# A change to a kernel

A Trainium2 kernel in raw Bass. Each change is traced through the code before it is run; then its result is given, and at the end why.

## The inputs

From the reference program:

~~~python
kernel_name = 'mk_prb_d1_jaxref_r4_0c0792'
~~~

The reference program's inputs, by name, type and shape:

~~~text
L0_attn_x: float32 [8, 512, 256]
L0_attn_Wq: float32 [256, 1024]
L0_attn_Wk: float32 [256, 256]
L0_attn_Wv: float32 [256, 256]
L0_attn_Wo: float32 [1024, 256]
L0_ffn_w_router: float32 [256]
L0_ffn_W1: float32 [256, 1024]
L0_ffn_b1: float32 [1024]
L0_ffn_W2: float32 [1024, 256]
L0_ffn_b2: float32 [256]
~~~

## The kernel

This version passes the check below. Parts that the changes do not touch are left out, as marked.

~~~python
import math
from contextlib import ExitStack
import numpy as np
import concourse.bass as bass
import concourse.mybir as mybir
F32 = mybir.dt.float32
F32R = mybir.dt.float32r
BF16 = mybir.dt.bfloat16
ALU = mybir.AluOpType
ACT = mybir.ActivationFunctionType
AX = mybir.AxisListType
P = 128
B, L, D = 8, 512, 256
H, KV, HD = 16, 4, 64
HALF = HD // 2
G = H // KV
F = 1024
TT = L // P
DK = D // P
FC = F // P
SEL = L // 2
RT = SEL // P
STEPS = B * KV
EPS = 1e-5
# ... lines 25 to 31 stand in the diff
        return ctx.enter_context(nc.psum_tensor(name, [P, 512], F32))
    def sem(name):
        return ctx.enter_context(nc.semaphore(name))
# ... lines 35 to 42 stand in the diff
    xh, xl = sb("xh", [P, 2, TT, D], F32R), sb("xl", [P, 2, TT, D], F32R)
    xTh, xTl = sb("xTh", [P, 2, DK, L], F32R), sb("xTl", [P, 2, DK, L], F32R)
    stats, both, mean = sb("stats", [P, 2, TT, 6]), sb("both", [P, 3, TT, 2]), sb("mean", [P, 2, TT])
    vare, rstd = sb("vare", [P, 2, TT]), sb("rstd", [P, 2, TT])
    score, th, wt = sb("score", [P, 2, TT]), sb("th", [P, 2, TT]), sb("wt", [P, 2, TT])
    prod = sb("prod", [P, TT, D], BF16)
    srow, cmp = sb("srow", [P, L]), sb("cmp", [P, 2, L], BF16)
    rk, rank = sb("rk", [P, 2, 2, TT]), sb("rank", [P, 2, TT])
    Gm, GT = sb("Gm", [P, 2, TT, SEL], F32R), sb("GT", [P, 2, RT, L], F32R)
# ... lines 52 to 67 stand in the diff
    score_done, srow_mm, srow_done = sem("score_done"), sem("srow_mm"), sem("srow_done")
    th_done, wt_done = sem("th_done"), sem("wt_done")
    cmp_done, rank_done, rrow_mm = sem("cmp_done"), sem("rank_done"), sem("rrow_mm")
    g_done, gt_done = sem("g_done"), sem("gt_done")
    sel_mm, sel_done, h_mm, gelu_done = sem("sel_mm"), sem("sel_done"), sem("h_mm"), sem("gelu_done")
# ... lines 73 to 153 stand in the diff
                    if past(b, 1):
                        act.wait_ge(h_mm, FC // 2 * b)
                    act.activation(dst[:], bank_sel[part][:], ACT.Copy).then_inc(sel_done, 1)
            if f is not None:
                act.wait_ge(xn_done, TT * (f + 1))
                if past(f, 2):
                    act.wait_ge(sel_mm, 2 * (f - 1))
                act.activation(xh[:, par], xn[:, par], ACT.Copy).then_inc(xh_done, 1)
                for k in range(DK):
                    act.wait_ge(xt_mm, DK * f + k + 1)
                    if past(f, 2):
                        act.wait_ge(xt_out, 32 * (f - 1))
                    act.activation(xTh[:, par, k], bank_xt[k][:], ACT.Copy).then_inc(xth_done, 1)
            if b is not None:
                for c2 in range(FC // 2 + 1):
                    if c2 < FC // 2:
                        act.wait_ge(h_mm, FC // 2 * b + c2 + 1)
                        if past(b, 1):
                            act.wait_ge(gl_done, FC // 2 * (b - 1) + c2 + 1)
                        for c in (2 * c2, 2 * c2 + 1):
                            act.activation(g[:, c], bank_h[c2 % 2][:, (c % 2) * SEL:(c % 2 + 1) * SEL],
                                           ACT.Gelu_apprx_tanh, bias=bias1[:, c:c + 1]).then_inc(gelu_done, 1)
                    if c2 > 0:
                        act.wait_ge(gelu_done, FC * b + 2 * c2)
                        if past(b, 1):
                            act.wait_ge(y_mm, RT * b)
                        act.activation(gh[:, 2 * c2 - 2:2 * c2], g[:, 2 * c2 - 2:2 * c2], ACT.Copy).then_inc(gh_done, 1)
            if f is not None:
                act.wait_ge(srow_mm, f + 1)
                if past(f, 1):
                    act.wait_ge(cmp_done, 2 * TT * f)
                act.activation(srow[:], bank_row[:], ACT.Copy).then_inc(srow_done, 1)
                act.wait_ge(score_done, TT * (f + 1))
                if past(f, 2):
# ... lines 188 to 272 stand in the diff
                    dve.wait_ge(sel_mm, 2 * (f - 1))
# ... lines 274 to 282 stand in the diff
                    dve.wait_ge(scat_mm, TT * (f - 1))
                for r in range(RT):
                    dve.tensor_scalar(GT[:, par, r], bank_row[:], iotac[:, r:r + 1], None,
                                      ALU.is_equal).then_inc(gt_done, 1)
            if b is not None:
                back = 1 - par
                dve.wait_ge(res_done, b + 1)
                dve.wait_ge(wt_done, b + 1)
                if past(b, 1):
                    dve.wait_ge(rs_out, 16 * b)
                for t in range(TT):
                    dve.wait_ge(scat_mm, TT * b + 2 * (t // 2) + 2)
# ... lines 295 to 307 stand in the diff
                if past(b, 1):
                    pe.wait_ge(rs_done, TT * b)
                for part, src in enumerate((xh, xl)):
                    for k in range(DK):
                        for t in range(TT):
                            last = pe.matmul(bank_sel[part][:, k * SEL:(k + 1) * SEL],
# ... lines 314 to 361 stand in the diff
                pe.wait_ge(srow_done, f + 1)
                for t in range(TT):
                    last = pe.transpose(bank_row[:, t * P:(t + 1) * P],
# ... lines 365 to 383 stand in the diff
        return ctx.enter_context(nc.psum_tensor("a_" + name, shape, F32))
    def sem(name):
        return ctx.enter_context(nc.semaphore("a_" + name))
# ... lines 387 to 398 stand in the diff
    qs, ks = sb("qs", [P, 4, L], F32R), sb("ks", [P, 4, L], F32R)
    q1, q2 = sb("q1", [P, KV, G, L], F32R), sb("q2", [P, 2, G, L], F32R)
    k1, k2 = sb("k1", [P, KV, L], F32R), sb("k2", [P, KV, L], F32R)
    vs, v = sb("vs", [P, TT, KV * HD]), sb("v", [P, KV, TT, HD])
# ... lines 403 to 412 left out
    w_in, w_hi, w_lo, c_in = sem("w_in"), sem("w_hi"), sem("w_lo"), sem("c_in")
    rows_set, mem_set = sem("rows_set"), sem("mem_set")
# ... lines 415 to 442 left out
    def batches(eng, body):
        body(0)
        with eng.Fori(1, B - 1) as b:
            body(b)
        body(B - 1)
    def max_unit(b, g, u):
        ahead = g + (1 if u < UNITS // 2 else 2)
# ... lines 450 to 460 stand in the diff
        def load_xt(b):
            sp.dma_start(xT[:].rearrange("p a k l -> p a (k l)").bitcast(F32),
                         dram["xt"][b].rearrange("a p k l -> p a (k l)").bitcast(F32)).then_inc(xt_in, 16)
        def load_acc(b):
            sp.dma_start(acc[:], dram["res"][b].rearrange("(t p) d -> p t d", p=P)).then_inc(acc_in, 16)
        def store_out(b):
            sp.wait_ge(acc_done, 2 * TT * (b + 1))
            sp.dma_start(dram["out"][b].rearrange("(t p) d -> p t d", p=P), acc[:]).then_inc(out_done, 16)
# ... lines 469 to 488 left out
        def place_k(f, g, r):
# ... lines 490 to 493 left out
            hi, lo = ks[j * HD:(j + 1) * HD, n], ks[j * HD:(j + 1) * HD, 2 + n]
# ... lines 495 to 501 left out
        def place_q2(f, slot, r):
# ... lines 503 to 506 left out
            for part in range(2):
                for j in range(2):
                    sp.dma_start(heads[part * HD:(part + 1) * HD, :, j].bitcast(F32),
                                 qs[j * HD:(j + 1) * HD, 2 * part:2 * part + 2].bitcast(F32)).then_inc(q2_in[slot], 16)
        def place_max(f, g):
            for row, src, ready in ((ROW_MAX, nmh, neg_hi), (ROW_MAX + 1, nml, neg_lo)):
                sp.wait_ge(ready, f + 1)
# ... lines 514 to 529 stand in the diff
        place_q1(0, 0, 1)
        place_q2(0, 0, 1)
# ... lines 532 to 573 left out
    def _(pool):
# ... lines 575 to 614 left out
        batches(pool, body)
        output_lo(2 * STEPS - 2, OT - 2)
# ... lines 617 to 628 stand in the diff
        for g in range(KV):
            act.activation(q1[ROW_SLOPE:ROW_MAX, g],
                           slopes[ROW_SLOPE:ROW_MAX, g * G:(g + 1) * G].rearrange("p (h o) -> p h o", o=1)
                           .to_broadcast([ROW_MAX - ROW_SLOPE, G, L]), ACT.Copy).then_inc(rows_set, 1)
        def project_queries(r, before):
            for n in range(2):
# ... lines 635 to 637 left out
                act.activation(straight[:, n], bank_f[n][:], ACT.Copy).then_inc(proj_done, 1)
# ... lines 639 to 648 left out
        def queries_hi(r, b, g, n):
            if past(b, 1) or g > 0:
                placed, last = (b, g - 1) if g else (b - 1, KV - 1)
# ... lines 652 to 675 left out
        def output_hi(r, slot, b, g):
# ... lines 677 to 681 left out
            act.activation(oh[:, slot], o[:], ACT.Copy).then_inc(oh_done, 1)
# ... lines 683 to 688 left out
        project_queries(2, 1)
        values(0)
# ... lines 691 to 698 stand in the diff
                queries = not (is_last(b) and g >= 2)
                for u in range(UNITS):
                    n, kt, r = UNITS * s + u, u % TT, 2 * s + u // TT
                    act.wait_ge(score_mm, n + 1)
                    if past(b, 1) or n >= TT:
# ... lines 704 to 710 stand in the diff
                        output_hi(2 * s - 2, (2 * g - 2) % OT, *((b, g - 1) if g else (b - 1, KV - 1)))
                    if g == 1 and u == 3 and not is_last(b):
# ... lines 713 to 732 left out
        output_hi(2 * STEPS - 2, OT - 2, B - 1, KV - 1)
        invert(2 * STEPS - 1)
# ... lines 735 to 749 stand in the diff
            dve.tensor_tensor(halves_swapped, halves_swapped, sin[:], ALU.mult).then_inc(rot_mul, 1)
            dve.wait_ge(rot_mul, 4 * r + 2 * n + 2)
            dve.tensor_tensor(heads, heads, halves_swapped, ALU.add).then_inc(rot_sum, 1)
        def rotate_queries(r, step, n):
            dve.wait_ge(swap_in, SWAP_IN * (step + 1))
# ... lines 755 to 772 left out
        def normalize(r):
            dve.wait_ge(rden_done, r + 1)
            if past(r, 1):
                dve.wait_ge(ol_done, r)
            dve.tensor_tensor(o[:], bank_d[:], rden[:], ALU.mult).then_inc(den_read, 1)
            dve.wait_ge(den_read, r + 1)
            dve.scalar_tensor_tensor(out=o[:], in0=o[:], scalar=-2.0, in1=rden[:], op0=ALU.add,
                                     op1=ALU.mult).then_inc(newton_done, 1)
            dve.wait_ge(newton_done, r + 1)
            dve.wait_ge(raw_done, r + 1)
            dve.scalar_tensor_tensor(out=o[:], in0=o[:], scalar=-1.0, in1=o_raw[:], op0=ALU.mult,
                                     op1=ALU.mult).then_inc(o_done, 1)
        def add_output(b, half, t):
# ... lines 786 to 791 left out
            dve.tensor_tensor(acc[:, t], bank_f[t % 2][:, 0:D], acc[:, t], ALU.add).then_inc(acc_done, 1)
        for n in range(2):
            rotate_keys(0, 0, n)
        for step in range(2):
            for n in range(2):
                rotate_queries(1 + step, step, n)
        for i in range(UNITS):
            maxima(0, 0, i)
# ... lines 800 to 807 stand in the diff
                queries = not (is_last(b) and g >= 2)
                for u in range(UNITS):
# ... lines 810 to 834 left out
    def _(pe):
# ... lines 836 to 897 left out
        def scores(b, g, u):
# ... lines 899 to 904 left out
            for j in range(2):
                h = 2 * (u // TT) + j
                pe.matmul(bank_s[:, j], k1[0:ROWS, g, kt * P:(kt + 1) * P], q1[0:ROWS, g, h], start=True, stop=False)
                last = pe.matmul(bank_s[:, j], k2[:, g, kt * P:(kt + 1) * P], q2[:, g % 2, h], start=False, stop=True)
            last.then_inc(score_mm, 1)
        def weighted_values(b, g, u):
# ... lines 911 to 917 left out
            for j in range(2):
                last = pe.matmul(bank_o[j * HD:(j + 1) * HD], v[:, g, kt], p[:, kt, j], start=(kt == 0), stop=(kt == TT - 1))
            last.then_inc(pv_mm, 1)
        def row_sums(r, transposed):
# ... lines 922 to 924 left out
            if transposed is not None:
                pe.wait_ge(neg_lo, transposed + 1)
# ... lines 927 to 936 stand in the diff
        for half in range(2):
            after_projection(half, 2)
            values(half)
        queries(2, lambda bank: after_values(bank, 0))
        pe.wait_ge(rows_set, 2 * KV)
# ... lines 942 to 957 left out
        def body(b):
            for g in range(KV):
                s = 4 * b + g
                nxt = not is_last(b)
                for u in range(UNITS):
# ... lines 963 to 979 left out
                    if g == 2 and u >= 5:
                        if u < 7:
                            if nxt:
                                after_projection(u - 5, projected_queries(b, 2))
# ... lines 984 to 990 stand in the diff
                        weighted_values(b, g, u - 1)
                    elif past(b, 1) or g > 0:
                        weighted_values(b if g else b - 1, (g - 1) % KV, UNITS - 1)
                    if u == 4 and not (is_last(b) and g == KV - 1):
# ... lines 995 to 997 left out
                    if u == 5:
                        row_sums(2 * s, None if is_last(b) and g == KV - 1 else s + 1)
        batches(pe, body)
        weighted_values(B - 1, KV - 1, UNITS - 1)
        row_sums(2 * STEPS - 1, None)
        for t in range(TT):
            if t < 2:
# ... lines 1005 to 1014 stand in the diff
        return np.ascontiguousarray(w.reshape((k, P) + w.shape[1:]).swapaxes(0, 1).reshape(P, -1))
    angle = (np.arange(L, dtype=np.float32)[:, None]
             * (np.float32(1.0) / np.float32(10000.0) ** (np.arange(0, HD, 2, dtype=np.float32) / np.float32(HD)))[None])
# ... lines 1018 to 1024 stand in the diff
        "Wq": rows(L0_attn_Wq, DK),
        "Wk": rows(L0_attn_Wk, DK),
        "Wv": rows(L0_attn_Wv, DK),
        "Wo": rows(L0_attn_Wo, H * HD // P),
        "W1": rows(L0_ffn_W1, DK),
        "W2": rows(L0_ffn_W2, FC),
        "b1": rows(L0_ffn_b1, FC),
        "b2": np.ascontiguousarray(L0_ffn_b2.reshape(1, D)),
        "router": np.ascontiguousarray(L0_ffn_w_router.reshape(1, D)),
        "cos": np.ascontiguousarray(np.tile(np.cos(angle).T, (4, 1))),
        "sin": np.ascontiguousarray(np.tile(np.concatenate([-np.sin(angle).T, np.sin(angle).T]), (2, 1))),
# ... lines 1036 to 1042 stand in the diff
def kernel(**inputs):
    import concourse.bacc as bacc
    from concourse.bass_utils import run_bass_kernel_spmd
    nc = bacc.Bacc("TRN2", target_bir_lowering=False, num_devices=1)
    arrays = host_arrays(**{name: np.asarray(a) for name, a in inputs.items()})
    dram = {name: nc.dram_tensor("in_" + name, a.shape, mybir.dt.from_np(a.dtype), kind="ExternalInput").ap()
            for name, a in arrays.items()}
    dram["xt"] = nc.dram_tensor("scratch_xt", [B, 2, P, DK, L], F32R).ap()
    dram["res"] = nc.dram_tensor("scratch_res", [B, L, D], F32).ap()
    dram["out"] = nc.dram_tensor("out", [B, L, D], F32, kind="ExternalOutput").ap()
# ... lines 1053 to 1055 left out
~~~

## The check

Each version is built for the chip and then run in the instruction-level simulator with its race detector on. The run must end, and the outputs must be finite and agree with the reference within bounds. A version can fail by a data race, a semaphore race, a deadlock, NaN or inf, wrong values, a read of memory that it has not written, or a refusal by the build. The simulator fills memory that was never written with NaN and refuses most reads of bytes that still belong to an earlier tile.

## Change 1, to the kernel above

~~~diff
--- before.py
+++ after.py
@@ -25,7 +25,18 @@
 ROW_SLOPE, ROW_MAX, ROWS = HD, HD + 2, HD + 4
 def past(b, n):
     return not isinstance(b, int) or b >= n
-def phase_one(nc, dram, ctx):
+class Kept:
+    def __init__(self, nc, ctx):
+        def sb(name, shape, dt=F32):
+            return ctx.enter_context(nc.sbuf_tensor("kept_" + name, shape, dt))
+        self.ident = sb("ident", [P, P])
+        self.cos, self.sin = sb("cos", [P, L]), sb("sin", [P, L])
+        self.Wqh, self.Wql = sb("Wqh", [P, DK, H * HD], F32R), sb("Wql", [P, DK, H * HD], F32R)
+        self.Wkh, self.Wkl = sb("Wkh", [P, DK, KV * HD], F32R), sb("Wkl", [P, DK, KV * HD], F32R)
+        self.Wvh, self.Wvl = sb("Wvh", [P, DK, KV * HD], F32R), sb("Wvl", [P, DK, KV * HD], F32R)
+def flat(w):
+    return w[:].rearrange("p k c -> p (k c)")
+def phase_one(nc, dram, ctx, kept):
     def sb(name, shape, dt=F32):
         return ctx.enter_context(nc.sbuf_tensor(name, shape, dt))
     def ps(name):
@@ -35,8 +46,8 @@
     W1h, W1l = sb("W1h", [P, DK, F], F32R), sb("W1l", [P, DK, F], F32R)
     W2h, W2l = sb("W2h", [P, FC, D], F32R), sb("W2l", [P, FC, D], F32R)
     stage = sb("stage", [P, 2, FC * D])
-    ident, iota = sb("ident", [P, P]), sb("iota", [P, SEL])
-    iotac, earlier = sb("iotac", [P, RT]), sb("earlier", [P, TT, L])
+    ident, iota, iotac = kept.ident, sb("iota", [P, SEL]), sb("iotac", [P, RT])
+    earlier = sb("earlier", [P, (2 * TT - 1) * P])
     router, bias1, bias2 = sb("router", [P, D]), sb("bias1", [P, FC]), sb("bias2", [P, RT, D])
     mhalf = sb("mhalf", [P, TT])
     x, xn, res = (sb(n, [P, 2, TT, D]) for n in ("x", "xn", "res"))
@@ -52,16 +63,19 @@
     xsh, xsl = sb("xsh", [P, DK * SEL], F32R), sb("xsl", [P, DK * SEL], F32R)
     g = sb("g", [P, FC, SEL])
     gh, gl = sb("gh", [P, FC, SEL], F32R), sb("gl", [P, FC, SEL], F32R)
-    y = sb("y", [P, RT * D])
-    yh, yl = sb("yh", [P, RT * D], F32R), sb("yl", [P, RT * D], F32R)
+    y = sb("y", [P, RT, D])
+    yh, yl = sb("yh", [P, RT, D], F32R), sb("yl", [P, RT, D], F32R)
     rs = sb("rs", [P, TT, D])
     bank_xt = [ps("bank_xt0"), ps("bank_xt1")]
     bank_row = ps("bank_row")
     bank_sel = [ps("bank_sel0"), ps("bank_sel1")]
     bank_h = [ps("bank_h0"), ps("bank_h1")]
-    bank_y = ps("bank_y")
-    w_in, c_in, x_in = sem("w_in"), sem("c_in"), sem("x_in")
-    w_hi, w_lo, mh_set = sem("w_hi"), sem("w_lo"), sem("mh_set")
+    bank_y = [ps("bank_y"), bank_h[0]]
+    w_in, c_in, late_in = sem("w_in"), sem("c_in"), sem("late_in")
+    x_in = [sem("x_in0"), sem("x_in1")]
+    attn_in, attn_hi, attn_lo = sem("attn_in"), sem("attn_hi"), sem("attn_lo")
+    w_hi, w_lo, mem_set = sem("w_hi"), sem("w_lo"), sem("mem_set")
+    CONSTANTS = 16 * 5
     bn_done, ag_done, vare_done, rstd_done = sem("bn_done"), sem("ag_done"), sem("vare_done"), sem("rstd_done")
     xn_done, xh_done, xl_done, res_done = sem("xn_done"), sem("xh_done"), sem("xl_done"), sem("res_done")
     xt_mm, xth_done, xtl_done, xt_out = sem("xt_mm"), sem("xth_done"), sem("xtl_done"), sem("xt_out")
@@ -73,81 +87,92 @@
     gh_done, gl_done, y_mm, y_done = sem("gh_done"), sem("gl_done"), sem("y_mm"), sem("y_done")
     yh_done, yl_done, scat_mm, rs_done, rs_out = (
         sem("yh_done"), sem("yl_done"), sem("scat_mm"), sem("rs_done"), sem("rs_out"))
-    def pipeline(eng, step):
-        step(0, None, 0)
-        step(1, 0, 1)
-        with eng.Fori(1, B // 2) as i:
-            step(2 * i, 2 * i - 1, 0)
-            step(2 * i + 1, 2 * i, 1)
-        step(None, B - 1, 0)
+    def pipeline(eng, step, after=None):
+        for i in range(3):
+            step(i, i - 1 if i > 0 else None, i - 2 if i > 1 else None, (i - 1) % 2)
+            if after:
+                after(i)
+        with eng.Fori(1, B // 2 - 1) as i:
+            step(2 * i + 1, 2 * i, 2 * i - 1, 0)
+            step(2 * i + 2, 2 * i + 1, 2 * i, 1)
+        step(B - 1, B - 2, B - 3, 0)
+        step(None, B - 1, B - 2, 1)
+        step(None, None, B - 1, 0)
+    KVW, QW = DK * KV * HD, DK * H * HD
+    ATTENTION = ((kept.Wkh, kept.Wkl, 0, KVW, 1.0, "Wk"), (kept.Wvh, kept.Wvl, KVW, KVW, 1.0, "Wv"),
+                 (kept.Wqh, kept.Wql, FC * D, QW, HD ** -0.5, "Wq"))
+    def staged(n, size):
+        return stage[:].rearrange("p a n -> p (a n)")[:, n:n + size]
     block = ctx.enter_context(nc.Block())
     @block.sync
     def _(sp):
         def load_x(b, par):
             if past(b, 2):
                 sp.wait_ge(res_done, b - 1)
-            sp.dma_start(x[:, par], dram["x"][b].rearrange("(t p) d -> p t d", p=P)).then_inc(x_in, 16)
+            sp.dma_start(x[:, par], dram["x"][b].rearrange("(t p) d -> p t d", p=P)).then_inc(x_in[par], 16)
         load_x(0, 0)
         sp.dma_start(ident[:], dram["ident"]).then_inc(c_in, 16)
         sp.dma_start(router[:], dram["router"].to_broadcast([P, D])).then_inc(c_in, 16)
+        load_x(1, 1)
+        sp.dma_start(stage[:, 0], dram["W1"]).then_inc(w_in, 16)
         sp.dma_start(iota[:], dram["iota"].to_broadcast([P, SEL])).then_inc(c_in, 16)
         sp.dma_start(iotac[:], dram["iotac"]).then_inc(c_in, 16)
-        sp.dma_start(earlier[:], dram["earlier"]).then_inc(c_in, 16)
-        sp.dma_start(bias1[:], dram["b1"]).then_inc(c_in, 16)
+        sp.dma_start(earlier[:, (TT - 1) * P:TT * P], dram["earlier"]).then_inc(c_in, 16)
+        sp.dma_start(stage[:, 1], dram["W2"]).then_inc(w_in, 16)
+        sp.dma_start(bias1[:], dram["b1"]).then_inc(late_in, 16)
         for r in range(RT):
-            sp.dma_start(bias2[:, r], dram["b2"].to_broadcast([P, D])).then_inc(c_in, 16)
-        sp.dma_start(stage[:, 0], dram["W1"]).then_inc(w_in, 16)
-        sp.dma_start(stage[:, 1], dram["W2"]).then_inc(w_in, 16)
-        load_x(1, 1)
-        def step(f, b, par):
+            sp.dma_start(bias2[:, r], dram["b2"].to_broadcast([P, D])).then_inc(late_in, 16)
+        sp.dma_start(kept.cos[:], dram["cos"]).then_inc(late_in, 16)
+        sp.dma_start(kept.sin[:], dram["sin"]).then_inc(late_in, 16)
+        def step(n, f, b, par):
             if f is not None:
+                if not isinstance(f, int) or f + 2 < B:
+                    load_x(f + 2, par)
                 sp.wait_ge(xth_done, DK * (f + 1))
                 sp.wait_ge(xtl_done, DK * (f + 1))
                 sp.dma_start(dram["xt"][f, 0].bitcast(F32), xTh[:, par].bitcast(F32)).then_inc(xt_out, 16)
                 sp.dma_start(dram["xt"][f, 1].bitcast(F32), xTl[:, par].bitcast(F32)).then_inc(xt_out, 16)
             if b is not None:
-                if not isinstance(b, int) or b + 2 < B:
-                    load_x_next(b, 1 - par)
                 sp.wait_ge(rs_done, TT * (b + 1))
                 sp.dma_start(dram["res"][b].rearrange("(t p) d -> p t d", p=P), rs[:]).then_inc(rs_out, 16)
-        def load_x_next(b, par):
-            load_x(b + 2, par)
-        step(0, None, 0)
-        step(1, 0, 1)
-        with sp.Fori(1, B // 2 - 1) as i:
-            step(2 * i, 2 * i - 1, 0)
-            step(2 * i + 1, 2 * i, 1)
-        step(B - 2, B - 3, 0)
-        step(B - 1, B - 2, 1)
-        step(None, B - 1, 0)
+        def attention_weights(i):
+            if i == 1:
+                sp.wait_ge(w_lo, 2)
+                for _, _, n, size, _, name in ATTENTION:
+                    sp.dma_start(staged(n, size), dram[name]).then_inc(attn_in, 16)
+        pipeline(sp, step, attention_weights)
         sp.wait_ge(rs_out, 16 * B)
         sp.wait_ge(xt_out, 2 * 16 * B)
     @block.gpsimd
     def _(pool):
-        pool.memset(mhalf[:], -0.5).then_inc(mh_set, 1)
-        def step(f, b, par):
-            if f is None:
-                return
-            if isinstance(f, int) and f == 0:
-                pool.wait_ge(mh_set, 1)
-            pool.wait_ge(vare_done, f + 1)
-            pool.tensor_tensor(rstd[:, par], vare[:, par], mhalf[:], ALU.pow).then_inc(rstd_done, 1)
-            pool.wait_ge(xn_done, TT * (f + 1))
-            if past(f, 2):
-                pool.wait_ge(rs_done, TT * (f - 1))
-            pool.tensor_tensor(res[:, par], x[:, par], xn[:, par], ALU.add).then_inc(res_done, 1)
-            pool.wait_ge(xh_done, f + 1)
-            if past(f, 2):
-                pool.wait_ge(sel_mm, 2 * (f - 1))
-            pool.tensor_tensor(xl[:, par], xn[:, par], xh[:, par].bitcast(F32), ALU.subtract).then_inc(xl_done, 1)
+        pool.memset(mhalf[:], -0.5).then_inc(mem_set, 1)
+        pool.memset(earlier[:, 0:(TT - 1) * P], 1.0).then_inc(mem_set, 1)
+        pool.memset(earlier[:, TT * P:], 0.0).then_inc(mem_set, 1)
+        def step(n, f, b, par):
+            if f is not None:
+                pool.wait_ge(xn_done, TT * (f + 1))
+                if past(f, 2):
+                    pool.wait_ge(rs_done, TT * (f - 1))
+                pool.tensor_tensor(res[:, par], x[:, par], xn[:, par], ALU.add).then_inc(res_done, 1)
+            if n is not None:
+                if isinstance(n, int) and n == 0:
+                    pool.wait_ge(mem_set, 1)
+                pool.wait_ge(vare_done, n + 1)
+                pool.tensor_tensor(rstd[:, 1 - par], vare[:, 1 - par], mhalf[:], ALU.pow).then_inc(rstd_done, 1)
+            if f is not None:
+                pool.wait_ge(xh_done, f + 1)
+                if past(f, 2):
+                    pool.wait_ge(sel_mm, 2 * (f - 1))
+                pool.tensor_tensor(xl[:, par], xn[:, par], xh[:, par].bitcast(F32), ALU.subtract).then_inc(xl_done, 1)
+            if b is not None:
+                for c2 in range(FC // 2):
+                    pool.wait_ge(gh_done, FC // 2 * b + c2 + 1)
+                    pool.tensor_tensor(gl[:, 2 * c2:2 * c2 + 2], g[:, 2 * c2:2 * c2 + 2],
+                                       gh[:, 2 * c2:2 * c2 + 2].bitcast(F32), ALU.subtract).then_inc(gl_done, 1)
         pipeline(pool, step)
     @block.scalar
     def _(act):
-        act.wait_ge(w_in, 32)
-        act.activation(W1h[:].rearrange("p k n -> p (k n)"), stage[:, 0], ACT.Copy).then_inc(w_hi, 1)
-        act.activation(W2h[:].rearrange("p k n -> p (k n)"), stage[:, 1], ACT.Copy).then_inc(w_hi, 1)
-        act.wait_ge(c_in, 16 * 8)
-        def step(f, b, par):
+        def step(n, f, b, par):
             if b is not None:
                 for part, dst in enumerate((xsh, xsl)):
                     act.wait_ge(sel_mm, 2 * b + part + 1)
@@ -188,85 +213,83 @@
                     act.wait_ge(wt_done, f - 1)
                 act.activation(th[:, par], score[:, par], ACT.Tanh, scale=0.5).then_inc(th_done, 1)
             if b is not None:
-                act.wait_ge(y_done, b + 1)
-                if past(b, 1):
-                    act.wait_ge(scat_mm, TT * b)
-                act.activation(yh[:], y[:], ACT.Copy).then_inc(yh_done, 1)
-        pipeline(act, step)
+                for r in range(RT):
+                    act.wait_ge(y_done, RT * b + r + 1)
+                    if past(b, 1):
+                        act.wait_ge(scat_mm, TT * b)
+                    act.activation(yh[:, r], y[:, r], ACT.Copy).then_inc(yh_done, 1)
+        def weights(i):
+            if i == 1:
+                for n, w in enumerate((W1h, W2h)):
+                    act.wait_ge(w_in, 32)
+                    act.activation(flat(w), stage[:, n], ACT.Copy).then_inc(w_hi, 1)
+            if i == 2:
+                act.wait_ge(attn_in, 3 * 16)
+                for hi, _, at, size, scale, _ in ATTENTION:
+                    act.activation(flat(hi), staged(at, size), ACT.Copy, scale=scale).then_inc(attn_hi, 1)
+        act.wait_ge(late_in, 5 * 16)
+        pipeline(act, step, weights)
     @block.vector
     def _(dve):
-        dve.wait_ge(w_hi, 2)
-        dve.tensor_tensor(W1l[:].rearrange("p k n -> p (k n)"), stage[:, 0],
-                          W1h[:].rearrange("p k n -> p (k n)").bitcast(F32), ALU.subtract).then_inc(w_lo, 1)
-        dve.tensor_tensor(W2l[:].rearrange("p k n -> p (k n)"), stage[:, 1],
-                          W2h[:].rearrange("p k n -> p (k n)").bitcast(F32), ALU.subtract).then_inc(w_lo, 1)
-        dve.wait_ge(c_in, 16 * 8)
-        def step(f, b, par):
+        def statistics(n, slot):
+            dve.wait_ge(x_in[slot], 8 * (n - slot) + 16)
+            for t in range(TT):
+                dve.bn_stats(stats[:, slot, t], x[:, slot, t]).then_inc(bn_done, 1)
+            dve.wait_ge(bn_done, TT * (n + 1))
+            even, odd = stats[:, slot, :, 1:3], stats[:, slot, :, 4:6]
+            dve.tensor_tensor(both[:, 0], even, odd, ALU.add).then_inc(ag_done, 1)
+            dve.tensor_tensor(both[:, 1], even, odd, ALU.subtract).then_inc(ag_done, 1)
+            dve.wait_ge(ag_done, 5 * n + 2)
+            dve.tensor_scalar(mean[:, slot], both[:, 0, :, 0], 0.5, None, ALU.mult).then_inc(ag_done, 1)
+            dve.tensor_scalar(both[:, 2, :, 0], both[:, 0, :, 1], 1.0 / D, EPS, ALU.mult, ALU.add).then_inc(ag_done, 1)
+            dve.scalar_tensor_tensor(out=both[:, 2, :, 1], in0=both[:, 1, :, 0], scalar=0.25, in1=both[:, 1, :, 0],
+                                     op0=ALU.mult, op1=ALU.mult).then_inc(ag_done, 1)
+            dve.wait_ge(ag_done, 5 * (n + 1))
+            dve.tensor_tensor(vare[:, slot], both[:, 2, :, 0], both[:, 2, :, 1], ALU.add).then_inc(vare_done, 1)
+        def normalize(n, slot):
+            dve.wait_ge(rstd_done, n + 1)
+            if past(n, 2):
+                dve.wait_ge(xl_done, n - 1)
+                dve.wait_ge(xt_mm, DK * (n - 1))
+                dve.wait_ge(score_done, TT * (n - 1))
+            for t in range(TT):
+                dve.tensor_scalar(xn[:, slot, t], x[:, slot, t], mean[:, slot, t:t + 1], rstd[:, slot, t:t + 1],
+                                  ALU.subtract, ALU.mult).then_inc(xn_done, 1)
+        def step(n, f, b, par):
             if f is not None:
-                dve.wait_ge(x_in, 16 * (f + 1))
-                for t in range(TT):
-                    dve.bn_stats(stats[:, par, t], x[:, par, t]).then_inc(bn_done, 1)
-                dve.wait_ge(bn_done, TT * (f + 1))
-                even, odd = stats[:, par, :, 1:3], stats[:, par, :, 4:6]
-                dve.tensor_tensor(both[:, 0], even, odd, ALU.add).then_inc(ag_done, 1)
-                dve.tensor_tensor(both[:, 1], even, odd, ALU.subtract).then_inc(ag_done, 1)
-                dve.wait_ge(ag_done, 5 * f + 2)
-                dve.tensor_scalar(mean[:, par], both[:, 0, :, 0], 0.5, None, ALU.mult).then_inc(ag_done, 1)
-                dve.tensor_scalar(both[:, 2, :, 0], both[:, 0, :, 1], 1.0 / D, EPS, ALU.mult, ALU.add).then_inc(ag_done, 1)
-                dve.scalar_tensor_tensor(out=both[:, 2, :, 1], in0=both[:, 1, :, 0], scalar=0.25, in1=both[:, 1, :, 0],
-                                         op0=ALU.mult, op1=ALU.mult).then_inc(ag_done, 1)
-                dve.wait_ge(ag_done, 5 * (f + 1))
-                dve.tensor_tensor(vare[:, par], both[:, 2, :, 0], both[:, 2, :, 1], ALU.add).then_inc(vare_done, 1)
-                dve.wait_ge(rstd_done, f + 1)
-                if past(f, 2):
-                    dve.wait_ge(xl_done, f - 1)
-                    dve.wait_ge(xt_mm, DK * (f - 1))
-                    dve.wait_ge(score_done, TT * (f - 1))
-                for t in range(TT):
-                    dve.tensor_scalar(xn[:, par, t], x[:, par, t], mean[:, par, t:t + 1], rstd[:, par, t:t + 1],
-                                      ALU.subtract, ALU.mult).then_inc(xn_done, 1)
                 dve.wait_ge(xn_done, TT * (f + 1))
                 for t in range(TT):
                     dve.tensor_tensor_reduce(out=prod[:, t], in0=xn[:, par, t], in1=router[:], scale=1.0, scalar=0.0,
                                              op0=ALU.mult, op1=ALU.add,
                                              accum_out=score[:, par, t:t + 1]).then_inc(score_done, 1)
+            if n is not None:
+                statistics(n, 1 - par)
+            if f is not None:
                 for k in range(DK):
                     dve.wait_ge(xth_done, DK * f + k + 1)
                     dve.tensor_tensor(xTl[:, par, k], bank_xt[k][:], xTh[:, par, k].bitcast(F32),
                                       ALU.subtract).then_inc(xtl_done, 1)
-            if b is not None:
-                for c2 in range(FC // 2):
-                    dve.wait_ge(gh_done, FC // 2 * b + c2 + 1)
-                    dve.tensor_tensor(gl[:, 2 * c2:2 * c2 + 2], g[:, 2 * c2:2 * c2 + 2],
-                                      gh[:, 2 * c2:2 * c2 + 2].bitcast(F32), ALU.subtract).then_inc(gl_done, 1)
-            if f is not None:
                 dve.wait_ge(srow_done, f + 1)
                 for t in range(TT):
                     for part in range(2):
-                        n = 2 * TT * f + 2 * t + part
-                        if past(n, 2):
-                            dve.wait_ge(cmp_done, n - 1)
+                        i = 2 * TT * f + 2 * t + part
+                        if past(i, 2):
+                            dve.wait_ge(cmp_done, i - 1)
                         own = score[:, par, t:t + 1]
                         if part == 0:
                             dve.tensor_scalar(cmp[:, part], srow[:], own, None, ALU.is_gt, ALU.add,
                                               accum_out=rk[:, par, 0, t:t + 1]).then_inc(cmp_done, 1)
                         else:
-                            dve.scalar_tensor_tensor(out=cmp[:, part], in0=srow[:], scalar=own, in1=earlier[:, t],
+                            at = (TT - 1 - t) * P
+                            dve.scalar_tensor_tensor(out=cmp[:, part], in0=srow[:], scalar=own, in1=earlier[:, at:at + L],
                                                      op0=ALU.is_equal, op1=ALU.mult,
                                                      accum_out=rk[:, par, 1, t:t + 1]).then_inc(cmp_done, 1)
                 dve.wait_ge(cmp_done, 2 * TT * (f + 1))
                 if past(f, 2):
                     dve.wait_ge(rrow_mm, f - 1)
                 dve.tensor_tensor(rank[:, par], rk[:, par, 0], rk[:, par, 1], ALU.add).then_inc(rank_done, 1)
-                dve.wait_ge(th_done, f + 1)
-                if past(f, 2):
-                    dve.wait_ge(rs_done, TT * (f - 1))
-                dve.tensor_scalar(wt[:, par], th[:, par], 0.5, 0.5, ALU.mult, ALU.add).then_inc(wt_done, 1)
-            if b is not None:
-                dve.wait_ge(y_mm, RT * (b + 1))
-                if past(b, 1):
-                    dve.wait_ge(yl_done, b)
-                dve.tensor_tensor(y[:], bank_y[:], bias2[:].rearrange("p r n -> p (r n)"), ALU.add).then_inc(y_done, 1)
+            if n is not None:
+                normalize(n, 1 - par)
             if f is not None:
                 dve.wait_ge(rank_done, f + 1)
                 if past(f, 2):
@@ -274,9 +297,18 @@
                 for t in range(TT):
                     dve.tensor_scalar(Gm[:, par, t], iota[:], rank[:, par, t:t + 1], None,
                                       ALU.is_equal).then_inc(g_done, 1)
+                dve.wait_ge(th_done, f + 1)
+                if past(f, 2):
+                    dve.wait_ge(rs_done, TT * (f - 1))
+                dve.tensor_scalar(wt[:, par], th[:, par], 0.5, 0.5, ALU.mult, ALU.add).then_inc(wt_done, 1)
             if b is not None:
-                dve.wait_ge(yh_done, b + 1)
-                dve.tensor_tensor(yl[:], y[:], yh[:].bitcast(F32), ALU.subtract).then_inc(yl_done, 1)
+                for r in range(RT):
+                    dve.wait_ge(y_mm, RT * b + r + 1)
+                    if past(b, 1):
+                        dve.wait_ge(yl_done, RT * b)
+                    dve.tensor_tensor(y[:, r], bank_y[r][:, 0:D], bias2[:, r], ALU.add).then_inc(y_done, 1)
+                    dve.wait_ge(yh_done, RT * b + r + 1)
+                    dve.tensor_tensor(yl[:, r], y[:, r], yh[:, r].bitcast(F32), ALU.subtract).then_inc(yl_done, 1)
             if f is not None:
                 dve.wait_ge(rrow_mm, f + 1)
                 if past(f, 2):
@@ -295,13 +327,44 @@
                     dve.scalar_tensor_tensor(out=rs[:, t], in0=bank_sel[t // 2][:, (t % 2) * D:(t % 2 + 1) * D],
                                              scalar=wt[:, back, t:t + 1], in1=res[:, back, t],
                                              op0=ALU.mult, op1=ALU.add).then_inc(rs_done, 1)
-        pipeline(dve, step)
+        def weights(i):
+            if i == 0:
+                dve.wait_ge(c_in, CONSTANTS)
+                dve.wait_ge(mem_set, 3)
+            if i == 1:
+                for n, (lo, hi) in enumerate(((W1l, W1h), (W2l, W2h))):
+                    dve.wait_ge(w_hi, n + 1)
+                    dve.tensor_tensor(flat(lo), stage[:, n], flat(hi).bitcast(F32), ALU.subtract).then_inc(w_lo, 1)
+                dve.wait_ge(late_in, 5 * 16)
+            if i == 2:
+                for n, (hi, lo, at, size, scale, _) in enumerate(ATTENTION):
+                    dve.wait_ge(attn_hi, n + 1)
+                    dve.scalar_tensor_tensor(out=flat(lo), in0=staged(at, size), scalar=scale,
+                                             in1=flat(hi).bitcast(F32), op0=ALU.mult,
+                                             op1=ALU.subtract).then_inc(attn_lo, 1)
+        pipeline(dve, step, weights)
+        dve.wait_ge(attn_lo, 3)
     @block.tensor
     def _(pe):
-        pe.wait_ge(c_in, 16 * 8)
-        pe.wait_ge(w_lo, 2)
-        def step(f, b, par):
+        def step(n, f, b, par):
             back = 1 - par
+            if f is not None:
+                if isinstance(f, int) and f == 0:
+                    pe.wait_ge(c_in, CONSTANTS)
+                pe.wait_ge(xn_done, TT * (f + 1))
+                if past(f, 1):
+                    pe.wait_ge(xtl_done, DK * f)
+                for k in range(DK):
+                    for t in range(TT):
+                        last = pe.transpose(bank_xt[k][:, t * P:(t + 1) * P], xn[:, par, t, k * P:(k + 1) * P], ident[:])
+                    last.then_inc(xt_mm, 1)
+                pe.wait_ge(score_done, TT * (f + 1))
+                if past(f, 1):
+                    pe.wait_ge(gt_done, RT * f)
+                for t in range(TT):
+                    last = pe.transpose(bank_row[:, t * P:(t + 1) * P],
+                                        score[:, par, t:t + 1].to_broadcast([P, P]), ident[:])
+                last.then_inc(srow_mm, 1)
             if b is not None:
                 pe.wait_ge(g_done, TT * (b + 1))
                 pe.wait_ge(xl_done, b + 1)
@@ -314,48 +377,34 @@
                                              src[:, back, t, k * P:(k + 1) * P], Gm[:, back, t],
                                              start=(t == 0), stop=(t == TT - 1))
                     last.then_inc(sel_mm, 1)
-            if f is not None:
-                pe.wait_ge(xn_done, TT * (f + 1))
-                if past(f, 1):
-                    pe.wait_ge(xtl_done, DK * f)
-                for k in range(DK):
-                    for t in range(TT):
-                        last = pe.transpose(bank_xt[k][:, t * P:(t + 1) * P], xn[:, par, t, k * P:(k + 1) * P], ident[:])
-                    last.then_inc(xt_mm, 1)
-            if b is not None:
+                if isinstance(b, int) and b == 0:
+                    pe.wait_ge(w_lo, 2)
                 pe.wait_ge(sel_done, 2 * (b + 1))
+                if past(b, 1):
+                    pe.wait_ge(y_done, RT * b)
                 for c2 in range(FC // 2):
                     if past(b, 1) or c2 >= 2:
                         pe.wait_ge(gelu_done, FC * b + 2 * (c2 - 1))
                     for c in (2 * c2, 2 * c2 + 1):
                         out = bank_h[c2 % 2][:, (c % 2) * SEL:(c % 2 + 1) * SEL]
-                        n = 0
+                        i = 0
                         for w, xs in ((W1h, xsh), (W1l, xsh), (W1h, xsl)):
                             for k in range(DK):
                                 last = pe.matmul(out, w[:, k, c * P:(c + 1) * P], xs[:, k * SEL:(k + 1) * SEL],
-                                                 start=(n == 0), stop=(n == 3 * DK - 1))
-                                n += 1
+                                                 start=(i == 0), stop=(i == 3 * DK - 1))
+                                i += 1
                     last.then_inc(h_mm, 1)
-            if f is not None:
-                pe.wait_ge(score_done, TT * (f + 1))
-                if past(f, 1):
-                    pe.wait_ge(gt_done, RT * f)
-                for t in range(TT):
-                    last = pe.transpose(bank_row[:, t * P:(t + 1) * P],
-                                        score[:, par, t:t + 1].to_broadcast([P, P]), ident[:])
-                last.then_inc(srow_mm, 1)
-            if b is not None:
-                if past(b, 1):
-                    pe.wait_ge(y_done, b)
                 for r in range(RT):
-                    n = 0
+                    out = bank_y[r][:, 0:D]
+                    for c in range(FC):
+                        if r == 0 and c % 2 == 0:
+                            pe.wait_ge(gh_done, FC // 2 * b + c // 2 + 1)
+                        for w in (W2h, W2l):
+                            pe.matmul(out, gh[:, c, r * P:(r + 1) * P], w[:, c], start=(c == 0 and w is W2h), stop=False)
                     for c in range(FC):
                         if r == 0 and c % 2 == 0:
                             pe.wait_ge(gl_done, FC // 2 * b + c // 2 + 1)
-                        for gs, w in ((gh, W2h), (gl, W2h), (gh, W2l)):
-                            last = pe.matmul(bank_y[:, r * D:(r + 1) * D], gs[:, c, r * P:(r + 1) * P], w[:, c],
-                                             start=(n == 0), stop=(n == 3 * FC - 1))
-                            n += 1
+                        last = pe.matmul(out, gl[:, c, r * P:(r + 1) * P], W2h[:, c], start=False, stop=(c == FC - 1))
                     last.then_inc(y_mm, 1)
             if f is not None:
                 pe.wait_ge(rank_done, f + 1)
@@ -365,19 +414,19 @@
                                         rank[:, par, t:t + 1].to_broadcast([P, P]), ident[:])
                 last.then_inc(rrow_mm, 1)
             if b is not None:
-                pe.wait_ge(yl_done, b + 1)
+                pe.wait_ge(yl_done, RT * (b + 1))
                 pe.wait_ge(gt_done, RT * (b + 1))
                 for t in range(TT):
-                    n = 0
+                    i = 0
                     for r in range(RT):
                         for part in (yh, yl):
                             last = pe.matmul(bank_sel[t // 2][:, (t % 2) * D:(t % 2 + 1) * D],
-                                             GT[:, back, r, t * P:(t + 1) * P], part[:, r * D:(r + 1) * D],
-                                             start=(n == 0), stop=(n == 2 * RT - 1))
-                            n += 1
+                                             GT[:, back, r, t * P:(t + 1) * P], part[:, r],
+                                             start=(i == 0), stop=(i == 2 * RT - 1))
+                            i += 1
                     last.then_inc(scat_mm, 1)
         pipeline(pe, step)
-def phase_two(nc, dram, ctx):
+def phase_two(nc, dram, ctx, kept):
     def sb(name, shape, dt=F32):
         return ctx.enter_context(nc.sbuf_tensor("a_" + name, shape, dt))
     def ps(name, shape):
@@ -387,12 +436,9 @@
     PAIRS = H // 2
     OT = PAIRS // 2
     UNITS = TT * G // 2
-    Wqh, Wql = sb("Wqh", [P, DK, H * HD], F32R), sb("Wql", [P, DK, H * HD], F32R)
-    Wkh, Wkl = sb("Wkh", [P, DK, KV * HD], F32R), sb("Wkl", [P, DK, KV * HD], F32R)
-    Wvh, Wvl = sb("Wvh", [P, DK, KV * HD], F32R), sb("Wvl", [P, DK, KV * HD], F32R)
+    Wqh, Wql, Wkh, Wkl, Wvh, Wvl = kept.Wqh, kept.Wql, kept.Wkh, kept.Wkl, kept.Wvh, kept.Wvl
     Woh, Wol = sb("Woh", [P, PAIRS, D], F32R), sb("Wol", [P, PAIRS, D], F32R)
-    cos, sin = sb("cos", [P, L]), sb("sin", [P, L])
-    ident, ones = sb("ident", [P, P]), sb("ones", [P, HD])
+    cos, sin, ident, ones = kept.cos, kept.sin, kept.ident, sb("ones", [P, HD])
     slopes, keyrows = sb("slopes", [P, H]), sb("keyrows", [P, L])
     xT = sb("xT", [P, 2, DK, L], F32R)
     straight, swapped = sb("straight", [P, 2, L]), sb("swapped", [P, 2, L])
@@ -450,11 +496,8 @@
         if is_last(b) and ahead >= KV:
             return None
         return b + ahead // KV, ahead % KV, (u + UNITS // 2) % UNITS
-    def work(n, size):
-        return p[:].rearrange("p t h l -> p (t h l)")[:, n:n + size]
-    CONSTANTS = 16 * 5
-    KVW = DK * KV * HD
-    QW = DK * H * HD
+    CONSTANTS = 16 * 2
+    stage = p[:].rearrange("p t h l -> p (t h l)")[:, 0:PAIRS * D]
     block = ctx.enter_context(nc.Block())
     @block.sync
     def _(sp):
@@ -514,16 +557,9 @@
                 sp.dma_start(q1[row:row + 1, g].rearrange("o h (t c) -> o (h t) c", c=P).bitcast(F32),
                              src[0:G * TT, :].bitcast(F32)).then_inc(max_in, 16)
         load_xt(0)
-        sp.dma_start(work(0, KVW), dram["Wk"]).then_inc(w_in, 16)
-        sp.dma_start(work(QW, QW), dram["Wq"]).then_inc(w_in, 16)
-        sp.dma_start(work(KVW, KVW), dram["Wv"]).then_inc(w_in, 16)
-        sp.dma_start(cos[:], dram["cos"]).then_inc(c_in, 16)
-        sp.dma_start(sin[:], dram["sin"]).then_inc(c_in, 16)
-        sp.dma_start(ident[:], dram["ident"]).then_inc(c_in, 16)
         sp.dma_start(slopes[ROW_SLOPE:ROW_MAX, :], dram["slope_rows"]).then_inc(c_in, 16)
         sp.dma_start(keyrows[ROW_SLOPE:ROWS, :], dram["key_rows"]).then_inc(c_in, 16)
-        sp.wait_ge(w_lo, 3)
-        sp.dma_start(work(0, QW), dram["Wo"]).then_inc(w_in, 16)
+        sp.dma_start(stage, dram["Wo"]).then_inc(w_in, 16)
         swap_keys(0)
         swap_queries(1, None)
         place_k(0, 0, 0)
@@ -617,12 +653,7 @@
         output_lo(2 * STEPS - 1, OT - 1)
     @block.scalar
     def _(act):
-        def copy_hi(dst, src, scale=1.0):
-            act.activation(dst, src, ACT.Copy, scale=scale).then_inc(w_hi, 1)
         act.preload_act_table_set("natural_log_exp_and_others")
-        act.wait_ge(w_in, 3 * 16)
-        for w, n, size, scale in ((Wkh, 0, KVW, 1.0), (Wqh, QW, QW, HD ** -0.5), (Wvh, KVW, KVW, 1.0)):
-            copy_hi(w[:].rearrange("p k c -> p (k c)"), work(n, size), scale)
         act.wait_ge(c_in, CONSTANTS)
         for g in range(KV):
             act.activation(k1[ROW_SLOPE:ROWS, g], keyrows[ROW_SLOPE:ROWS, :], ACT.Copy).then_inc(rows_set, 1)
@@ -691,8 +722,8 @@
         for n in range(2):
             queries_hi(2, 0, 1, n)
         project_queries(3, 2)
-        act.wait_ge(w_in, 4 * 16)
-        copy_hi(Woh[:].rearrange("p k c -> p (k c)"), work(0, QW))
+        act.wait_ge(w_in, 16)
+        act.activation(flat(Woh), stage, ACT.Copy).then_inc(w_hi, 1)
         def body(b):
             for g in range(KV):
                 s = 4 * b + g
@@ -704,7 +735,7 @@
                         act.wait_ge(pv_mm, n - TT + 1)
                         act.wait_ge(psum_done, 3 * (r - 1) + max(kt, 1))
                     if isinstance(b, int) and b == 0 and n < 1:
-                        act.wait_ge(w_lo, 4)
+                        act.wait_ge(w_lo, 1)
                     act.activation(p[:, kt], bank_s[:], ACT.Exp).then_inc(exp_done, 1)
                     if u == 0 and (past(b, 1) or g > 0):
                         output_raw(2 * s - 1)
@@ -735,15 +766,6 @@
         output_hi(2 * STEPS - 1, OT - 1, B - 1, KV - 1)
     @block.vector
     def _(dve):
-        def lo(dst, src, hi, scale=1.0):
-            dve.scalar_tensor_tensor(out=dst, in0=src, scalar=scale, in1=hi, op0=ALU.mult,
-                                     op1=ALU.subtract).then_inc(w_lo, 1)
-        for i, (lo_part, hi_part, n, size, scale) in enumerate(
-                ((Wkl, Wkh, 0, KVW, 1.0), (Wql, Wqh, QW, QW, HD ** -0.5), (Wvl, Wvh, KVW, KVW, 1.0))):
-            dve.wait_ge(w_hi, i + 1)
-            lo(lo_part[:].rearrange("p k c -> p (k c)"), work(n, size),
-               hi_part[:].rearrange("p k c -> p (k c)").bitcast(F32), scale)
-        dve.wait_ge(c_in, CONSTANTS)
         dve.wait_ge(mem_set, 1)
         def rotate(r, n, heads, halves_swapped):
             dve.tensor_tensor(heads, heads, cos[:], ALU.mult).then_inc(rot_mul, 1)
@@ -800,8 +822,8 @@
         negate(0)
         for i in range(UNITS // 2):
             maxima(0, 1, i)
-        dve.wait_ge(w_hi, 4)
-        lo(Wol[:].rearrange("p k c -> p (k c)"), work(0, QW), Woh[:].rearrange("p k c -> p (k c)").bitcast(F32))
+        dve.wait_ge(w_hi, 1)
+        dve.tensor_tensor(flat(Wol), stage, flat(Woh).bitcast(F32), ALU.subtract).then_inc(w_lo, 1)
         def body(b):
             for g in range(KV):
                 s = 4 * b + g
@@ -927,10 +949,8 @@
             for j in range(2):
                 last = pe.matmul(bank_d[j * HD:(j + 1) * HD], ones[:], psum[:, j], start=True, stop=True)
             last.then_inc(den_mm, 1)
-        pe.wait_ge(w_lo, 3)
         pe.wait_ge(xt_in, 16)
         pe.wait_ge(mem_set, 2)
-        pe.wait_ge(c_in, CONSTANTS)
         keys(lambda bank: None)
         for g in range(2):
             queries(g, lambda bank: after_projection(bank, g))
@@ -984,7 +1004,7 @@
                             else:
                                 after_output(b - 1, 1, u - 3)
                         if isinstance(b, int) and b == 0 and u == 5:
-                            pe.wait_ge(w_lo, 4)
+                            pe.wait_ge(w_lo, 1)
                         for t in OUTPUTS[u]:
                             output(b, 0, t)
                     if u > 0:
@@ -1005,10 +1025,12 @@
                 after_output(B - 1, 0, t + 2)
             output(B - 1, 1, t)
 def build_program(nc, dram):
-    with ExitStack() as ctx:
-        phase_one(nc, dram, ctx)
-    with ExitStack() as ctx:
-        phase_two(nc, dram, ctx)
+    with ExitStack() as both:
+        kept = Kept(nc, both)
+        with ExitStack() as ctx:
+            phase_one(nc, dram, ctx, kept)
+        with ExitStack() as ctx:
+            phase_two(nc, dram, ctx, kept)
 def host_arrays(L0_attn_x, L0_attn_Wq, L0_attn_Wk, L0_attn_Wv, L0_attn_Wo, L0_ffn_w_router,
                 L0_ffn_W1, L0_ffn_b1, L0_ffn_W2, L0_ffn_b2):
     def rows(w, k):
@@ -1018,7 +1040,6 @@
     slopes = np.array([2.0 ** (-(h + 1) / 2) for h in range(H)], np.float32)
     bits = slopes.view(np.uint32)
     slope_hi = ((bits + 0x800) & 0xFFFFF000).astype(np.uint32).view(np.float32)
-    token = np.arange(L)
     pos = np.arange(L, dtype=np.float32)
     return {
         "x": np.ascontiguousarray(L0_attn_x),
@@ -1036,7 +1057,7 @@
         "ident": np.eye(P, dtype=np.float32),
         "iota": np.arange(SEL, dtype=np.float32).reshape(1, SEL),
         "iotac": np.ascontiguousarray(np.arange(SEL, dtype=np.float32).reshape(RT, P).T),
-        "earlier": rows((token[None, :] < token[:, None]).astype(np.float32), TT).reshape(P, TT, L),
+        "earlier": np.ascontiguousarray(np.arange(P)[None, :] < np.arange(P)[:, None]).astype(np.float32),
         "slope_rows": np.stack([slope_hi, slopes - slope_hi]),
         "key_rows": np.stack([pos, pos, np.ones_like(pos), np.ones_like(pos)]),
     }
~~~

### Trace

1. Inventory, in diff order.
- `Kept` adds ident, cos, sin and the Wq/Wk/Wv hi and lo parts. `flat` is a helper.
- `earlier` shrinks to `[P, 7*128]`; y, yh and yl become `[P, RT, D]`; `bank_y = [ps("bank_y"), bank_h[0]]`.
- Semaphores: `x_in` becomes two; `late_in`, `attn_in`, `attn_hi`, `attn_lo` and `mem_set` are new.
- `pipeline` becomes three-stage `(n, f, b, par)` with an `after` hook.
- SP: constants split over `c_in` and `late_in`, `load_x` moved, attention weights staged.
- Pool: two memsets of `earlier`; `res`, `rstd` and `xl` reordered; `gl` moves here from DVE.
- ACT: `yh` per r, weight copies in hooks.
- DVE: `statistics` and `normalize` split, y/yl per r, lo parts in hooks.
- PE: both f transposes go first, y matmuls are regrouped, `y_done` wait before h.
- Phase two: kept tensors, `CONSTANTS = 32`, Wo alone staged in p, `w_lo`/`w_hi` thresholds 1. Host: `earlier` is `[P, P]`.

2. Trips. Steps 0 to 2 are (0,-,-,1), (1,0,-,0), (2,1,0,1). `Fori(1, 3)` gives (3,2,1,0), (4,3,2,1), (5,4,3,0), (6,5,4,1), then (7,6,5,0), (-,7,6,1), (-,-,7,0). par = f%2, n's slot is 1-par = n%2, and back = 1-par = b%2 throughout, b=7 included. In the loop f ≥ 2 and b ≥ 1, so a true `past` on a register is right.

3. Does each x load match its wait? `8*(n-slot)+16` gives n=0: 16, n=2: 32, n=1: 16, n=7: 64. Loads 0 and 1 are in the prologue; f = 0..5 load 2..7; f=6 skips, as 8 is not below 8. `load_x(f+2)` waits `res_done >= f+1`, and `res` waits `xn_done`, so every reader of the slot is finished. A slot's two loads are never in flight together.

4. Other DMA counts. `c_in`: ident, router, iota, iotac, earlier = 80. `late_in`: b1, two bias2, cos, sin = 80. `w_in` 32, `attn_in` 48. Every wait is for the full total. ACT waits `late_in` before bias1, and DVE waits it in `weights(1)`, before bias2 at b=0. DVE's router, iota and earlier come after `weights(0)` with `c_in` 80 and `mem_set` 3. PE waits `c_in` before its first ident use at f=0.

5. Can `mem_set >= 1` be met by the wrong memset? The Trainium skill's GPSIMD page has each core take instructions in order and an instruction complete only when all eight are done, so the first completion is mhalf's.

6. Mask. Slice start is (3-t)*128, so column block t' falls on block 3-t+t'. t' < t reads ones, t' = t reads `col < row`, t' > t reads zeros: the old matrix exactly. Memsets cover 0:384 and 512:896, the DMA 384:512; all 896 columns are written.

7. Staging. Wk 0:512, Wv 512:1024, Wq 2048:4096 fit in 4096. SP overwrites stage after `w_lo >= 2`, which DVE reaches after `w_hi`, so both readers are done. ACT waits `attn_in` 48, DVE waits `attn_hi`. SP waits for `w_lo` after its step 1, where `load_x(2)` has already been issued; batch 3 is loaded in its step 2, before statistics(3) needs it.

8. SBUF in phase one. Kept: 512+4096+16384+4096+4096 = 29184 B. W1, W2, stage 49152; iota, iotac, earlier, router, biases, mhalf 7736; x, xn, res 24576; xh, xl, xTh, xTl 32768; small statistics 480; prod, srow, cmp 6144; rk, rank 96; Gm, GT 16384; xsh, xsl 4096; g, gh, gl 24576; y, yh, yl, rs 10240. Sum 176248, with kept 205432, below about 212,800 by about 7,400. Phase two only moves its tensors.

9. PSUM: still eight banks. `bank_y[1]` is `bank_h[0]`. Can PE write it while ACT still reads h? At r=0, c=6 PE waits `gh_done >= 4b+4`; ACT's last gh waits `gelu_done >= 8b+8`, so all Gelu reads are over before r=1. Can the next h overwrite y? PE waits `y_done >= RT*b`, which is 2 at b=1 and 14 at b=7, after both reads. That wait also covers `bank_y[0]`. In each group only c=0 with W2h starts and no other group enters the bank before its stop. W2h*gh, W2l*gh and W2h*gl are the same products as before.

10. gl on Pool. Its operands are all SBUF. Pool overwrites gl after `gh_done` of b, and ACT's gh waited `y_mm >= RT*b`, so PE finished with gl. ACT's Gelu write waits `gl_done` 4(b-1)+c2+1, covering Pool's read of g. PE waits `gl_done` before gl.

11. y split. DVE writes y[:, r] after `y_mm` 2b+r+1 and `yl_done` 2b; ACT reads after `y_done` 2b+r+1; yl waits `yh_done` 2b+r+1. ACT waits `scat_mm` 4b before overwriting yh; DVE's previous rs loop waited the same count, covering yl. PE's scatter waits `yl_done` 2(b+1).

12. normalize(n) one batch ahead. The old xn of n-2 is free after `xl_done >= n-1` (Pool's res precedes xl; xl waits xh), `xt_mm >= 2(n-1)` and `score_done`. `both` was last read by vare(n-1), and DVE had already waited `rstd_done >= n`. rstd[slot] is rewritten only after `vare_done >= n+1`, which DVE issues after its wait on `xn_done >= TT*n`, so normalize(n-2) has read it. prod of f-1 is closed through `srow_done`, which rests on PE's `score_done` wait.

13. Deadlock in a middle step? PE's transposes need this step's scores and old `gt_done`; sel needs old g and xl; ACT copies sel, xh, xTh, then Gelu with PE's h; Pool does res, rstd (after `statistics`, which needs only x), xl, gl; PE's y needs gl only. ACT's srow then releases DVE's cmp, rank, normalize and Gm; PE sends rrow after y; DVE does y/yl, GT; PE scatters; DVE does rs. No cycle. At b=0 PE waits `w_lo` 2, raised in the hook after step 1, which needs nothing from step 2. At the tail n is None and Pool still runs gl for b=7.

14. bank_row: rank transposes follow PE's `srow_done`, and the next scores wait `gt_done >= RT*f`. wt now follows Gm, but rs still waits `wt_done >= b+1`.

15. Phase two removals. PE's `w_lo` 3 and `c_in` and DVE's `c_in` guarded tensors that phase one now completes: DVE ends on `attn_lo` 3, and `late_in` was waited. The block end already carries the DRAM hand-off, through SP's waits for `rs_out` and `xt_out` before it. `c_in` totals 32. Wo goes into p at once, exp waits `w_lo` 1, and PE waits `w_lo` 1 before the output projection. Some pool and PE lines are left out and are not judged.

16. Weighing. No fault follows from the printed lines. The riskiest new access is the r=1 result in `bank_h[0]`, closed before by `gh_done` and after by `pe.wait_ge(y_done, RT * b)`. The forecast is that the version passes; the residue is the unprinted lines.

Verdict before the run: it passes the check (chance of passing: 88 in 100).

### Result

The version passed the check.

## Why change 1 passed

A near version failed with a data race:

~~~text
PsumBankConflict: PSUM bank conflict (core 0): DVE READ(bank_y) and the earlier PE WRITE(bank_y) both use PSUM bank 7, partitions 0-31, and nothing orders them: the earlier instruction is PE instruction #140 and engine DVE is only synchronized with PE instructions through #116.
Prior Instruction I-1507 :  PE Matmult out=[dt.float32@bank_y_set+256:[[512, 128], [1, 256]]] in=[dt.float32r@W2h_set+1792:[[2048, 128], [1, 256]], dt.float32r@gl_set+1920:[[2048, 128], [1, 128]]] start_tensor_calc=False stop_tensor_calc=True tile_size=(128, 128) tile_position=(0, 0)  update:S[y_mm]++1
[cut]
~~~

From that version to this one:

~~~diff
--- before.py
+++ after.py
@@ -71,5 +71,5 @@
     bank_sel = [ps("bank_sel0"), ps("bank_sel1")]
     bank_h = [ps("bank_h0"), ps("bank_h1")]
-    bank_y = ps("bank_y")
+    bank_y = [ps("bank_y"), bank_h[0]]
     w_in, c_in, late_in = sem("w_in"), sem("c_in"), sem("late_in")
     x_in = [sem("x_in0"), sem("x_in1")]
@@ -307,5 +307,5 @@
                     if past(b, 1):
                         dve.wait_ge(yl_done, RT * b)
-                    dve.tensor_tensor(y[:, r], bank_y[:, r * D:(r + 1) * D], bias2[:, r], ALU.add).then_inc(y_done, 1)
+                    dve.tensor_tensor(y[:, r], bank_y[r][:, 0:D], bias2[:, r], ALU.add).then_inc(y_done, 1)
                     dve.wait_ge(yh_done, RT * b + r + 1)
                     dve.tensor_tensor(yl[:, r], y[:, r], yh[:, r].bitcast(F32), ALU.subtract).then_inc(yl_done, 1)
@@ -381,4 +381,6 @@
                     pe.wait_ge(w_lo, 2)
                 pe.wait_ge(sel_done, 2 * (b + 1))
+                if past(b, 1):
+                    pe.wait_ge(y_done, RT * b)
                 for c2 in range(FC // 2):
                     if past(b, 1) or c2 >= 2:
@@ -393,8 +395,6 @@
                                 i += 1
                     last.then_inc(h_mm, 1)
-                if past(b, 1):
-                    pe.wait_ge(y_done, RT * b)
                 for r in range(RT):
-                    out = bank_y[:, r * D:(r + 1) * D]
+                    out = bank_y[r][:, 0:D]
                     for c in range(FC):
                         if r == 0 and c % 2 == 0:
~~~

`y_mm` rises once per `r`. At 2b+1 the vector engine may read y for `r = 0`, while PE goes straight on with the 24 matmuls of `r = 1`. The easiest place to break is where those two overlap. Here `bank_y = [ps("bank_y"), bank_h[0]]` and `out = bank_y[r][:, 0:D]` put the two halves in different banks.

The near version kept both halves in one bank, at columns `r * D:(r + 1) * D`. Its message names the last `r = 1` matmul, PE #140, writing `bank_y_set+256`. DVE was synchronized only through #116, and 140 - 24 = 116, the last matmul of `r = 0`. The reader is likely the `tensor_tensor` of `r = 0`, which the message does not name. The columns are disjoint. The deciding rule is in the Trainium skill's PSUM page and in the message: two engines must be ordered per bank and quadrant, whatever the columns.

Borrowing `bank_h[0]` needs two orderings. Before `r = 1`, PE has waited `gh_done` up to 4b+4, and the last `gh` copy waited `gelu_done` 8b+8, so the Gelu reads are over. Before the next h, `pe.wait_ge(y_done, RT * b)` now stands ahead of the `c2` loop, so both y reads are finished. No run shows the split without that move.

On a chip. No chip run of this version is shown, and a pass in the simulator leaves that open.

The trace in hindsight. The forecast was right. Step 9 decided it: it closed the borrowed `bank_h[0]` on both sides with correct counts. It never put the vector read of `r = 0` against PE's `r = 1` writes, the overlap the near version failed on and the reason for the second bank.

Step 13 is false in "PE's y needs gl only": y also waits `gh_done`, 4b+1 up to 4b+4. The missed wait adds no cycle. The SBUF sum of step 8 recounts to 205432 bytes, about 7,400 below about 212,800.

Step 15's "The block end already carries the DRAM hand-off" rests on printed lines: SP ends phase one on its waits for `rs_out` and `xt_out`, and SP itself issues `load_xt` and `load_acc`; but no printed line shows that the end of the block holds the other engines, which the SBUF and PSUM reused by phase two need. The pass settles this and the unprinted lines for the simulator only.

To carry over. When one completion count is split so that a reader starts on the first half of a PSUM result, check that the producer's next half goes to another bank or quadrant or is ordered after that read, and that a borrowed bank is free of its old readers before and of its new readers after.
